# A change to a kernel

A Trainium2 kernel in raw Bass. Each change is traced through the code before it is run; then its result is given, and at the end why.

## The inputs

From the reference program:

~~~python
kernel_name = 'mk_prb_d1_jaxref_r4_5c1961'
~~~

The reference program's inputs, by name, type and shape:

~~~text
L0_attn_hidden_states: float32 [4, 1024, 256]
L0_attn_attn_norm_w: float32 [256]
L0_attn_Wq: float32 [256, 128]
L0_attn_Wk: float32 [256, 128]
L0_attn_Wv: float32 [256, 256]
L0_attn_Wg: float32 [256, 256]
L0_attn_Wgk1: float32 [256, 16]
L0_attn_Wgk2: float32 [16, 128]
L0_attn_bgk2: float32 [128]
L0_attn_gnorm_w: float32 [64]
L0_attn_Wo: float32 [256, 256]
L0_attn_mlp_norm_w: float32 [256]
L0_attn_W_gate: float32 [256, 704]
L0_attn_W_up: float32 [256, 704]
L0_attn_W_down: float32 [704, 256]
L0_ffn_norm_scale: float32 [256]
L0_ffn_w_router: float32 [8, 256]
L0_ffn_w_up: float32 [8, 1408, 256]
L0_ffn_w_down: float32 [8, 256, 704]
~~~

## The kernel

This version passes the check below. Parts that the changes do not touch are left out, as marked.

~~~python
from contextlib import ExitStack
import concourse.bass as bass
from concourse import mybir
ALU = mybir.AluOpType
ACT = mybir.ActivationFunctionType
AX = mybir.AxisListType.X
RMAX = bass.bass_isa.ReduceOp.max
F32 = mybir.dt.float32
F32R = mybir.dt.float32r
F16 = mybir.dt.float16
I32 = mybir.dt.int32
P = 128
U = 4
XS = 1024.0
WS = 8192.0
TINY = 1e-12
class Tile:
    def __init__(self, h, q):
        self.h, self.q = h, q
        self.i = h * U + q
    def back(self, k):
        d = (self.q - k) // U
        return Tile(self.h + d if d else self.h, (self.q - k) % U)
def wait(eng, sem, value):
    if isinstance(value, int) and value <= 0:
        return
    eng.wait_ge(sem, value)
def rep(ap, axis, n):
    a = ap.unsqueeze(axis)
    shape = list(a.shape)
    shape[axis] = n
    return a.to_broadcast(shape)
def program(nc, x, wqk, wvg, wgk1t, wgk2, bgk2, gnw, anw, mnw, fnw, wr, wo, wup, wdn, out):
    NTOK, D = x.shape
    NT = NTOK // P
    KD = D // P
    E = wr.shape[2]
    NH, TOPK, CH = 4, 2, 64
    DK, DV = wqk.shape[2] // 2, wvg.shape[2] // 2
    dk, dv = DK // NH, DV // NH
    QSCALE = float(dk) ** -0.5
    GSCALE = 1.0 / 16.0
    BT = 1024 // P
    R = E + 1
    NUP = wup.shape[3]
    HID = NUP // 2
    KH = (HID + P - 1) // P
    HT = HID - (KH - 1) * P
    MT = (NTOK * TOPK + E * (P - 1)) // P
    TT = NT + MT
    NSLOT = MT * P
    SL = [(0, 256), (256, 256), (512, HID - 512)]
    UPH, UPL, DNH, DNL = 0, KD * NUP, 2 * KD * NUP, 2 * KD * NUP + KH * D
    RW = DNL + KH * D
    ROW2 = NTOK + P
    assert KD == 2 and KH == 6 and NT == U * E and P == NH * dk and P == 2 * CH
    rows = nc.dram_tensor("rows", (ROW2 + NTOK, D), F32, kind="Internal").ap()
    meta = nc.dram_tensor("meta", (NSLOT, 2), I32, kind="Internal").ap()
    with ExitStack() as ctx:
        def sb(name, shape, dt=F32):
            return ctx.enter_context(nc.sbuf_tensor(name, shape, dt))
        made = {}
        def sem(name):
            if name not in made:
                made[name] = ctx.enter_context(nc.semaphore(name))
            return made[name]
        bank = [ctx.enter_context(nc.psum_tensor(f"bank{n}", [P, 512], F32)) for n in range(8)]
        ident = sb("ident", [P, P])
        ones = sb("ones", [P, P])
        tri = sb("tri", [P, P])
        fnw_sb = sb("fnw_sb", [P, KD])
# ... lines 72 to 75 left out
        ids = sb("ids", [P, TT, 2], I32)
        tab = sb("tab", [P, TT, 3])
# ... lines 78 to 81 left out
        meta_sb = sb("meta_sb", [P, MT, 2], I32)
        oneh = sb("oneh", [P, MT, E])
        iota_r = sb("iota_r", [P, E])
        ids2 = sb("ids2", [P, TT], I32)
# ... lines 86 to 90 left out
        idslot = sb("idslot", [P, U, 2], I32)
        tabslot = sb("tabslot", [P, U, 3])
        ysc = sb("ysc", [P, MT])
        xT_h = sb("xT_h", [P, 2, KD, P], F16)
        xT_l = sb("xT_l", [P, 2, KD, P], F16)
        sg = sb("sg", [P, HID])
        hid = sb("hid", [P, HID])
        hT_h = sb("hT_h", [P, KH, P], F16)
        hT_l = sb("hT_l", [P, KH, P], F16)
        yo = sb("yo", [P, U, D])
        pm = sb("pm", [P, KD])
        pmn = sb("pmn", [P, KD])
        pr = sb("pr", [P, 2])
        am = sb("am", [P, 2])
        amg = sb("amg", [P, 2])
        ia = sb("ia", [P, 2])
        am2 = sb("am2", [P, 1])
        fu = sb("fu", [P, KD])
        fd = sb("fd", [P, 1])
        wall0 = (nc.sbuf_base + 31) // 32 * 32
        wall = nc.alloc_sbuf_tensor_at("wall", [P, R, RW], F16, offset=wall0)
        assert wall0 + R * RW * 2 <= nc.sbuf_usable_end
        place = [wall0 + RW * 2]
        def over(name, shape, dt=F32):
            n = 4
            for s in shape[1:]:
                n *= s
            t = nc.alloc_sbuf_tensor_at(name, shape, dt, offset=place[0])
            place[0] += (n + 31) // 32 * 32
            assert place[0] <= wall0 + R * RW * 2
            return t
        CQ, CK, CV, CR, CO = DK, 2 * DK, 3 * DK, 3 * DK + 2 * DV, 3 * DK + 2 * DV + E
# ... lines 123 to 205 left out
        iota_e = over("iota_e", [P, E])
        iota_e8 = over("iota_e8", [P, E])
        iota_j = over("iota_j", [P, MT])
        cmp = over("cmp", [P, MT, E])
        rj = over("rj", [P, MT])
        NCST = 14 + 4 + NH + 8
        def part(r, first, n, p=P):
            return wall[0:p, bass.ds(r, 1), first:first + n].rearrange("p o n -> p (o n)")
        def up_ap(e, lo, k):
            return part(e, (UPH, UPL)[lo] + k * NUP, NUP)
        def dn_ap(e, lo):
            return part(e, (DNH, DNL)[lo], KH * D)
        def run2(eng, step):
            for q in range(U):
                step(0, q, q, 1)
            with eng.Fori(1, E - 1) as h:
                for q in range(U):
                    step(h, q, U + q, h + 1)
            for q in range(U):
                step(E - 1, q, (E - 1) * U + q, E, False)
            for q in range(U):
                step(E, q, NT + q)
            last = (TT - 1) // U
            with eng.Fori(E + 1, last) as h:
                for q in range(U):
                    step(h, q, (E + 1) * U + q)
            for i in range(last * U, TT + 4):
                step(i // U, i % U, i)
        block = ctx.enter_context(nc.Block())
        wsem = sem("weights_loaded")
        def phase1_done(eng):
            eng.wait_ge(sem("wo_done"), NT)
            eng.wait_ge(sem("n_ready"), NT)
            eng.wait_ge(sem("og1_ready"), NT)
            eng.wait_ge(sem("base_ready"), NT)
            for s in range(2):
                eng.wait_ge(sem(f"row_out{s}"), 16 * NT // 2)
                eng.wait_ge(sem(f"n_out{s}"), 16 * NT // 2)
                eng.wait_ge(sem(f"base_out{s}"), 16 * NT // 2)
        @block.sync
        def _(sp):
            for dst, src in (
                (w1r[:, :, CQ:CV], wqk.rearrange("k p n -> p k n")),
                (w1r[:, :, CV:CR], wvg.rearrange("k p n -> p k n")),
                (w1r[:, :, CR:CO], wr.rearrange("k p n -> p k n")),
                (w1r[:, :, CO:NC1], wo.rearrange("k p n -> p k n")),
                (gk1_sb[:], wgk1t), (gk2_sb[:], wgk2), (bgk[:], bgk2),
                (anw_sb[:], anw), (fnw_sb[:], fnw), (mnw_sb[:], mnw),
                (gnw_sb[0:dv, :], gnw), (gnw_sb[dv:2 * dv, :], gnw),
            ):
                sp.dma_start(dst, src).then_inc(wsem, 16)
            sp.dma_start(stage_u[:], wup[0].rearrange("k p n -> p k n")).then_inc(sem("stage_u_in"), 16)
            sp.dma_start(stage_d[:, 0:KH - 1, :], wdn[0, 0:(KH - 1) * P, :].rearrange("(c p) n -> p c n", p=P)).then_inc(sem("stage_d_in"), 16)
            sp.dma_start(stage_d[0:HT, KH - 1, :], wdn[0, (KH - 1) * P:HID, :]).then_inc(sem("stage_d_in"), 16)
            sp.wait_ge(sem("fill_ready"), 1)
            sp.dma_start(rows[NTOK:NTOK + P, :], zrow[:]).then_inc(sem("fill_out"), 16)
            def load(t):
                wait(sp, sem("xs_ready"), t.i - U + 1)
                wait(sp, sem("xr_ready"), t.i - U + 1)
                sp.dma_start(xin[:, t.q, :], x[bass.ds(t.i * P, P), :]).then_inc(sem(f"x_in{t.q}"), 16)
            def body(h, q, i):
                l = Tile(h, q)
                if i + 2 < NT:
                    load(l.back(-2))
                d = l.back(4)
                if 0 <= i - 4 < NT:
                    sp.wait_ge(sem("n_ready"), d.i + 1)
                    sp.dma_start(rows[bass.ds(d.i * P + ROW2, P), :], n_sb[:, d.q % 2, :]).then_inc(sem(f"n_out{d.q % 2}"), 16)
                    sp.wait_ge(sem("base_ready"), d.i + 1)
                    sp.dma_start(out[bass.ds(d.i * P, P), :], b_sb[:, d.q % 2, :]).then_inc(sem(f"base_out{d.q % 2}"), 16)
                if i < NT:
                    sp.wait_ge(sem("xr_ready"), l.i + 1)
                    sp.dma_start(rows[bass.ds(l.i * P, P), :], xr[:, q % 2, :]).then_inc(sem(f"row_out{q % 2}"), 16)
            def weights(e):
                sp.wait_ge(sem("up_lo"), 2 * e)
                sp.dma_start(stage_u[:], wup[bass.ds(e, 1), :, :, :].rearrange("o k p n -> p (o k) n")).then_inc(sem("stage_u_in"), 16)
                sp.wait_ge(sem("dn_lo"), e)
                sp.dma_start(stage_d[:, 0:KH - 1, :], wdn[bass.ds(e, 1), 0:(KH - 1) * P, :].rearrange("o (c p) n -> p (o c) n", p=P)).then_inc(sem("stage_d_in"), 16)
                sp.dma_start(stage_d[0:HT, KH - 1, :], wdn[bass.ds(e, 1), (KH - 1) * P:HID, :].rearrange("o p n -> (o p) n")).then_inc(sem("stage_d_in"), 16)
            load(Tile(0, 0))
            load(Tile(0, 1))
            for i in range(2 * U):
                body(i // U, i % U, i)
            with sp.Fori(2, NT // U - 1) as h:
                for q in range(U):
                    body(h, q, 2 * U + q)
            weights(1)
            for i in range(NT - U, NT + 4):
                body(i // U, i % U, i)
            with sp.Fori(2, R) as e:
                weights(e)
            for q in range(U):
                sp.wait_ge(sem(f"meta_out{q}"), 16 * NT * TOPK // U)
            sp.dma_start(meta_sb[:], meta.rearrange("(j p) c -> p j c", p=P)).then_inc(sem("meta_in"), 16)
        @block.gpsimd
        def _(pool):
            g = nc.gpsimd
            g.memset(ident[:], 0.0).then_inc(sem("cst"), 1)
            g.memset(ones[:], 1.0).then_inc(sem("cst"), 1)
            g.memset(smask[:], 1.0).then_inc(sem("cst"), 1)
            g.memset(hmask[:], 0.0).then_inc(sem("cst"), 1)
# ... lines 307 to 312 left out
            g.memset(zrow[:], 0.0).then_inc(sem("fill_ready"), 1)
            g.iota(padm[:, :, 0], pattern=[[0, MT]], base=NTOK, channel_multiplier=1).then_inc(sem("padm"), 1)
            g.memset(padm[:, :, 1], 0).then_inc(sem("padm"), 1)
            pool.wait_ge(sem("padm"), 2)
            pool.wait_ge(sem("fill_ready"), 1)
            pool.wait_ge(sem("cst"), 10)
            g.dma_start(meta.rearrange("(j p) c -> p j c", p=P), padm[:]).then_inc(sem("added"), 16)
            g.memset(stage_d[HT:P, KH - 1, :], 0.0).then_inc(sem("cst"), 1)
            pool.wait_ge(sem("cst"), 11)
            g.affine_select(out=ident[:], in_=ident[:], compare_op=ALU.not_equal, fill=1.0, base=0,
# ... lines 323 to 340 left out
            g.iota(iota_j[:], pattern=[[P, MT]], base=0, channel_multiplier=0, allow_small_or_imprecise_dtypes=True).then_inc(sem("cst"), 1)
            g.iota(ids[:, 0:NT, 0], pattern=[[P, NT]], base=ROW2, channel_multiplier=1).then_inc(sem("cst"), 1)
            g.iota(ids[:, 0:NT, 1], pattern=[[P, NT]], base=0, channel_multiplier=1).then_inc(sem("cst"), 1)
            g.memset(etab[:, 0:NT], 0).then_inc(sem("cst"), 1)
            g.iota(pairs[:, :, :, 0], pattern=[[P, NT], [0, TOPK]], base=0, channel_multiplier=1).then_inc(sem("cst"), 1)
            def allreduce(col):
                g.partition_all_reduce(am[:, col:col + 1], pr[:, col:col + 1], P, RMAX).then_inc(sem("am_up" if col == 0 else "am_dn"), 1)
            def body(h, q, i):
                l = Tile(h, q)
# ... lines 350 to 378 left out
            for i in range(2 * U):
                body(i // U, i % U, i)
                if i == 1:
                    pool.wait_ge(sem("pr_up"), 1)
                    allreduce(0)
                    pool.wait_ge(sem("pr_dn"), 1)
                    allreduce(1)
            with pool.Fori(2, NT // U) as h:
                for q in range(U):
                    body(h, q, 2 * U + q)
            for i in range(NT, NT + 4):
                body(i // U, i % U, i)
            phase1_done(pool)
            pool.wait_ge(sem("fill_out"), 16)
            pool.wait_ge(sem("added"), 16)
            pool.wait_ge(sem("slots_ready"), 2)
            def step(h, q, i, e=None, more=True):
                t = Tile(h, q)
                w = t.back(4)
                if i == NT:
                    pool.wait_ge(sem("tab_full"), 4)
                add = i >= 4 and i - 4 < TT
                if add:
                    pool.wait_ge(sem("y_ready"), w.i + 1)
                    wait(pool, sem("added"), w.i * 16 + 16)
                    g.tensor_copy(idslot[:, q, 1:2], ids2[:, bass.ds(w.i, 1)]).then_inc(sem("sid_ready"), 1)
                if i < TT:
                    wait(pool, sem("xt_done"), t.i - 3)
                    g.tensor_copy(idslot[:, q, 0:1], ids[:, bass.ds(t.i, 1), 0]).then_inc(sem("id_ready"), 1)
                if i < NT:
                    wait(pool, sem(f"meta_out{q}"), h * 16 * TOPK)
                    for k in range(TOPK):
                        g.tensor_copy(ptok[:, q, k, :], pairs[:, bass.ds(t.i, 1), k, :].rearrange("p o c -> p (o c)")).then_inc(sem("pt_ready"), 1)
                        g.tensor_copy(pslot[:, q, k:k + 1], slot_i[:, bass.ds(t.i, 1), k]).then_inc(sem("pt_ready"), 1)
                    pool.wait_ge(sem("pt_ready"), (t.i + 1) * 2 * TOPK)
                if add:
                    pool.wait_ge(sem("sid_ready"), w.i + 1)
                if e is not None and q < 2:
                    pool.wait_ge(sem("pr_up" if q == 0 else "pr_dn"), e + 1)
                if i < TT:
                    pool.wait_ge(sem("id_ready"), t.i + 1)
                    g.tensor_copy(tabslot[:, q, :], tab[:, bass.ds(t.i, 1), :].rearrange("p o c -> p (o c)")).then_inc(sem("tab_ready"), 1)
                    g.indirect_dma_start(out=xg[:, q, :], out_offset=None, in_=rows,
                                         in_offset=bass.IndirectOffsetOnAxis(ap=idslot[:, q, 0:1], axis=0)).then_inc(sem(f"x_gat{q}"), 16)
                if add:
                    g.indirect_dma_start(out=out, out_offset=bass.IndirectOffsetOnAxis(ap=idslot[:, q, 1:2], axis=0),
                                         in_=yo[:, q, :], in_offset=None, bounds_check=NTOK - 1, oob_is_err=False,
                                         compute_op=ALU.add).then_inc(sem("added"), 16)
                if i < NT:
                    for k in range(TOPK):
                        g.indirect_dma_start(out=meta, out_offset=bass.IndirectOffsetOnAxis(ap=pslot[:, q, k:k + 1], axis=0),
                                             in_=ptok[:, q, k, :], in_offset=None).then_inc(sem(f"meta_out{q}"), 16)
                if e is not None and q < 2:
                    allreduce(q)
            run2(pool, step)
            pool.wait_ge(sem("added"), 16 * TT + 16)
        @block.scalar
        def _(act):
            s = nc.scalar
            act.preload_act_table_set("natural_log_exp_and_others")
            for k in range(KD):
                act.wait_ge(sem("w1_scaled"), k + 1)
                s.activation(w1h[:, k, :], w1r[:, k, :], ACT.Copy).then_inc(sem("w1_hi"), 1)
            def hi_up(e, k):
                act.wait_ge(sem("fu_ready"), e + 1)
                s.activation(up_ap(e, 0, k), stage_u[:, k, :], ACT.Copy, scale=fu[:, k:k + 1]).then_inc(sem("up_hi"), 1)
            def hi_dn(e):
                act.wait_ge(sem("fd_ready"), e + 1)
                s.activation(dn_ap(e, 0), stage_d[:].rearrange("p c n -> p (c n)"), ACT.Copy, scale=fd[:]).then_inc(sem("dn_hi"), 1)
            def body(h, q, i):
                l = Tile(h, q)
                a, b, c, d = l.back(1), l.back(2), l.back(3), l.back(4)
                A, B, C = 0 <= i - 1 < NT, 0 <= i - 2 < NT, 0 <= i - 3 < NT
# ... lines 452 to 456 left out
                if B:
                    act.wait_ge(sem("kt_done"), b.i + 1)
                    wait(act, sem("m_done"), b.i - 1)
                    s.activation(ken[0:CH, bp, 0, :], bank[4][0:CH, P:2 * P], ACT.Copy).then_inc(sem("ken_ready"), 1)
                    s.activation(ken[CH:P, bp, 1, :], bank[4][CH:P, P:2 * P], ACT.Copy).then_inc(sem("ken_ready"), 1)
                if 0 <= i - 4 < NT:
                    act.wait_ge(sem("r2_ready"), d.i + 1)
                    wait(act, sem(f"n_out{1 - dp}"), 8 * (d.i - 1 - (1 - dp)) + 16)
                    s.activation(n_sb[:, dp, :], x2[:, dp, :], ACT.Copy, scale=r2[:, dp:dp + 1]).then_inc(sem("n_ready"), 1)
                if A:
                    act.wait_ge(sem("qk_done"), a.i + 1)
                    s.activation(au[:], bank[1][:, 0:P], ACT.Abs, bias=bgk[:]).then_inc(sem("au_ready"), 1)
                    act.wait_ge(sem("au_ready"), a.i + 1)
                    s.activation(e1[:], au[:], ACT.Exp, scale=-1.0).then_inc(sem("e1_ready"), 1)
                    act.wait_ge(sem("e1_ready"), a.i + 1)
                    wait(act, sem("gl_ready"), a.i)
                    s.activation(le[:], e1[:], ACT.Ln, bias=ones[:, 0:1]).then_inc(sem("le_ready"), 1)
                if i < NT:
                    act.wait_ge(sem("t1_done"), l.i + 1)
                    wait(act, sem("vg_done"), l.i - 1)
                    s.activation(xh[:, lp].rearrange("p k n -> p (k n)"), bank[0][:, 0:D], ACT.Copy).then_inc(sem("xh_ready"), 1)
                if C:
                    act.wait_ge(sem("t2_done"), c.i + 1)
                    wait(act, sem("wo_done"), c.i)
                    s.activation(oh_[:].rearrange("p k n -> p (k n)"), bank[6][:, 0:D], ACT.Copy).then_inc(sem("oh_ready"), 1)
                if A:
                    act.wait_ge(sem("bs_ready"), a.i + 1)
                    wait(act, sem("st_steps"), 5 * (a.i - 1))
                    s.activation(eb[:, ap, :], bs[:], ACT.Exp, scale=GSCALE).then_inc(sem("eb_ready"), 1)
                    wait(act, sem("ke_ready"), a.i)
                    s.activation(enb[:], bs[:], ACT.Exp, scale=-GSCALE).then_inc(sem("enb_ready"), 1)
                    act.wait_ge(sem("vg_done"), a.i + 1)
                    wait(act, sem("m_done"), a.i - 1)
                    wait(act, sem("o_done"), a.i - 1)
                    s.activation(v_sb[:, ap, :], bank[2][:, 0:DV], ACT.Copy).then_inc(sem("v_ready"), 1)
                    wait(act, sem("lg_ready"), a.i)
                    s.activation(eg[:], bank[2][:, DV:2 * DV], ACT.Exp, scale=-1.0).then_inc(sem("eg_ready"), 1)
                    act.wait_ge(sem("eg_ready"), a.i + 1)
                    wait(act, sem("sig_ready"), a.i)
                    s.activation(gs1[:], eg[:], ACT.Ln, bias=ones[:, 0:1]).then_inc(sem("lg_ready"), 1)
                if C:
                    act.wait_ge(sem("x2_ready"), c.i + 1)
                    s.activation(sq2[:], x2[:, cp, :], ACT.Square, accum_out=s2[:, cp:cp + 1]).then_inc(sem("s2_ready"), 1)
                if A:
                    act.wait_ge(sem("lg_ready"), a.i + 1)
                    wait(act, sem("gs_ready"), a.i)
                    s.activation(sig[:], gs1[:], ACT.Exp, scale=-1.0).then_inc(sem("sig_ready"), 1)
            for i in range(2 * U):
                body(i // U, i % U, i)
# ... lines 506 to 510 left out
            with act.Fori(2, NT // U) as h:
                for q in range(U):
                    body(h, q, 2 * U + q)
            for i in range(NT, NT + 4):
                body(i // U, i % U, i)
            act.wait_ge(sem("rt_ex"), 1)
            s.activation(ex[:].rearrange("p t e -> p (t e)"), sc2[:].rearrange("p t e -> p (t e)"), ACT.Exp).then_inc(sem("ex_ready"), 1)
            act.wait_ge(sem("rt_em2"), 1)
            s.activation(em2[:], m2[:], ACT.Exp).then_inc(sem("ex_ready"), 1)
            phase1_done(act)
            def step(h, q, i, e=None, more=True):
                t = Tile(h, q)
                u, d = t.back(1), t.back(2)
                if 0 <= i - 2 < TT:
                    act.wait_ge(sem("ht_done"), d.i + 1)
                    wait(act, sem("dn_done"), d.i)
                    s.activation(hT_h[:, 0:4, :].rearrange("p c n -> p (c n)"), bank[5][:], ACT.Copy).then_inc(sem("hth_ready"), 1)
                    s.activation(hT_h[:, 4, :], bank[6][:, 0:P], ACT.Copy).then_inc(sem("hth_ready"), 1)
                    s.activation(hT_h[0:HT, 5, :], bank[6][0:HT, P:2 * P], ACT.Copy).then_inc(sem("hth_ready"), 1)
                if i < TT:
                    act.wait_ge(sem("xt_done"), t.i + 1)
                    wait(act, sem("up_done"), 3 * (t.i - 1))
                    s.activation(xT_h[:, q % 2].rearrange("p k n -> p (k n)"), bank[0][:, 0:D], ACT.Copy, scale=XS).then_inc(sem("xth_ready"), 1)
                if 0 <= i - 1 < TT:
                    act.wait_ge(sem("tab_ready"), u.i + 1)
                    for n, (o, w) in enumerate(SL):
                        act.wait_ge(sem("up_done"), 3 * u.i + n + 1)
                        wait(act, sem("h_ready"), 3 * (u.i - 1) + n + 1)
                        s.activation(sg[:, o:o + w], bank[1 + n][:, 0:w], ACT.Silu, scale=tabslot[:, u.q, 0:1]).then_inc(sem("sg_ready"), 1)
                if e is not None:
                    if q < 2:
                        hi_up(e, q)
                    if q == 2:
                        hi_dn(e)
            run2(act, step)
        @block.vector
        def _(dve):
            v = nc.vector
            dve.wait_ge(wsem, 16 * 12)
            dve.wait_ge(sem("gk_done"), 2)
            for k in range(KD):
                v.tensor_scalar(w1r[:, k, 0:DK], bank[0][:, k * DK:(k + 1) * DK], anw_sb[:, k:k + 1], None, ALU.mult).then_inc(sem("w1_steps"), 1)
                v.tensor_scalar(w1r[:, k, CQ:CR], w1r[:, k, CQ:CR], anw_sb[:, k:k + 1], None, ALU.mult).then_inc(sem("w1_steps"), 1)
                v.tensor_scalar(w1r[:, k, CR:CO], w1r[:, k, CR:CO], fnw_sb[:, k:k + 1], None, ALU.mult).then_inc(sem("w1_steps"), 1)
                v.tensor_scalar(w1r[:, k, CO:NC1], w1r[:, k, CO:NC1], gnw_sb[:], None, ALU.mult).then_inc(sem("w1_scaled"), 1)
            for n, w in enumerate((mnw_sb, fnw_sb)):
                v.tensor_scalar(nneg[:, n, :], w[:], -1.0, None, ALU.mult).then_inc(sem("nabs_ready"), 1)
                dve.wait_ge(sem("nabs_ready"), 2 * n + 1)
                v.tensor_tensor(nabs[:, n, :], nneg[:, n, :], w[:], ALU.max).then_inc(sem("nabs_ready"), 1)
            dve.wait_ge(sem("w1_steps"), 3 * KD)
            for k in range(KD):
                dve.wait_ge(sem("w1_hi"), k + 1)
                v.tensor_tensor(w1l[:, k, :], w1r[:, k, :], w1h[:, k, :].bitcast(F32), ALU.subtract).then_inc(sem("w1_lo"), 1)
            dve.wait_ge(sem("cst"), NCST)
            def amax_up(e, n):
                dve.wait_ge(sem("stage_u_in"), (e + 1) * 16)
                v.tensor_reduce(pm[:], stage_u[:], AX, ALU.max, apply_absolute_value=True).then_inc(sem("pm_steps"), 1)
                dve.wait_ge(sem("pm_steps"), 2 * e + 1)
                v.tensor_tensor(pmn[:], pm[:], nabs[:, n, :], ALU.mult).then_inc(sem("pm_steps"), 1)
                dve.wait_ge(sem("pm_steps"), 2 * e + 2)
                v.tensor_reduce(pr[:, 0:1], pmn[:], AX, ALU.max).then_inc(sem("pr_up"), 1)
            def amax_dn(e):
                dve.wait_ge(sem("stage_d_in"), (e + 1) * 32)
                v.tensor_reduce(pr[:, 1:2], stage_d[:].rearrange("p c n -> p (c n)"), AX, ALU.max, apply_absolute_value=True).then_inc(sem("pr_dn"), 1)
            def scale_up(e, nw):
                n = sem("su_steps")
                dve.wait_ge(sem("am_up"), e + 1)
                v.tensor_scalar(amg[:, 0:1], am[:, 0:1], TINY, None, ALU.max).then_inc(n, 1)
                dve.wait_ge(n, 3 * e + 1)
                v.reciprocal(ia[:, 0:1], amg[:, 0:1]).then_inc(n, 1)
                v.tensor_scalar(ext[:, 0, bass.ds(e, 1)], amg[:, 0:1], 1.0 / (WS * XS), None, ALU.mult).then_inc(n, 1)
                dve.wait_ge(n, 3 * e + 3)
                v.tensor_scalar(fu[:], nw[:], ia[:, 0:1], WS, ALU.mult, ALU.mult).then_inc(sem("fu_ready"), 1)
                v.tensor_scalar(ext[:, 1, bass.ds(e, 1)], ia[:, 0:1], 0.5 / (WS * XS), None, ALU.mult).then_inc(sem("kap_ready"), 1)
            def scale_dn(e):
                n = sem("sd_steps")
                dve.wait_ge(sem("am_dn"), e + 1)
                v.tensor_scalar(amg[:, 1:2], am[:, 1:2], TINY, None, ALU.max).then_inc(n, 1)
                dve.wait_ge(n, 4 * e + 1)
                v.reciprocal(ia[:, 1:2], amg[:, 1:2]).then_inc(n, 1)
                v.tensor_tensor(am2[:], amg[:, 0:1], amg[:, 0:1], ALU.mult).then_inc(n, 1)
                dve.wait_ge(n, 4 * e + 3)
                v.tensor_scalar(fd[:], ia[:, 1:2], WS, None, ALU.mult).then_inc(sem("fd_ready"), 1)
                v.tensor_scalar(ext[:, 2, bass.ds(e, 1)], am2[:], amg[:, 1:2], 2.0 / WS, ALU.mult, ALU.mult).then_inc(n, 1)
            def lo_up(e, k):
                dve.wait_ge(sem("up_hi"), 2 * e + k + 1)
                v.scalar_tensor_tensor(up_ap(e, 1, k), stage_u[:, k, :], fu[:, k:k + 1], up_ap(e, 0, k), ALU.mult, ALU.subtract).then_inc(sem("up_lo"), 1)
            def lo_dn(e):
                dve.wait_ge(sem("dn_hi"), e + 1)
                v.scalar_tensor_tensor(dn_ap(e, 1), stage_d[:].rearrange("p c n -> p (c n)"), fd[:], dn_ap(e, 0), ALU.mult, ALU.subtract).then_inc(sem("dn_lo"), 1)
            def body(h, q, i):
                l = Tile(h, q)
                a, b, c = l.back(1), l.back(2), l.back(3)
                A, B, C = 0 <= i - 1 < NT, 0 <= i - 2 < NT, 0 <= i - 3 < NT
# ... lines 605 to 619 left out
                if i < NT:
                    dve.wait_ge(n, 2 * l.i + 2)
                    wait(dve, sem("sd_ready"), l.i)
                    v.tensor_scalar(ve[:, 0:1], mv[:, lp, 1:2], 1e-5, None, ALU.add).then_inc(sem("ve_ready"), 1)
                    v.tensor_scalar(ve[:, 1:2], mv[:, lp, 1:2], 1.0 + 1e-6, 1e-11, ALU.mult, ALU.add).then_inc(sem("ve_ready"), 1)
                if B:
# ... lines 626 to 678 left out
                if A:
                    dve.wait_ge(sem("eb_ready"), a.i + 1)
                    wait(dve, sem("qbd_ready"), a.i - 1)
                    wait(dve, sem("o_done"), a.i - 1)
                    v.scalar_tensor_tensor(qe[:, ap, :], bank[1][:, P:2 * P], QSCALE, eb[:, ap, :], ALU.mult, ALU.mult).then_inc(sem("qe_ready"), 1)
                    dve.wait_ge(sem("enb_ready"), a.i + 1)
                    wait(dve, sem("kt_done"), a.i - 1)
                    v.tensor_tensor(ke[:, ap, :], bank[1][:, 2 * P:3 * P], enb[:], ALU.mult).then_inc(sem("ke_ready"), 1)
                if C:
                    dve.wait_ge(sem("wo_done"), c.i + 1)
# ... lines 689 to 694 left out
                if A:
                    dve.wait_ge(sem("sig_ready"), a.i + 1)
                    wait(dve, sem("og_ready"), a.i - 1)
                    v.tensor_tensor(gs[:, ap, :], bank[2][:, DV:2 * DV], sig[:], ALU.mult).then_inc(sem("gs_ready"), 1)
            for i in range(2 * U):
                body(i // U, i % U, i)
# ... lines 701 to 717 left out
            def link(ins):
                rs[0] += 1
                ins.then_inc(sem("rt_steps"), 1)
                dve.wait_ge(sem("rt_steps"), rs[0])
            flat = lambda t: t[:].rearrange("p t e -> p (t e)")
            dve.wait_ge(sem("sc_ready"), NT)
            def pick(src, m, oh):
                link(v.tensor_reduce(m[:], src[:], AX, ALU.max))
                link(v.tensor_tensor(eqm[:], src[:], rep(m[:], 2, E), ALU.is_equal))
                link(v.scalar_tensor_tensor(key[:], eqm[:], float(-E), rep(iota_e8[:], 1, NT), ALU.mult, ALU.add))
                link(v.tensor_reduce(ix[:], key[:], AX, ALU.min))
                link(v.tensor_tensor(oh[:], rep(ix[:], 2, E), rep(iota_e[:], 1, NT), ALU.is_equal))
# ... lines 730 to 732 left out
            link(v.tensor_tensor(ohs[:], oh1[:], oh2[:], ALU.add))
            v.tensor_tensor(sc2[:], scores[:], rep(m1[:], 2, E), ALU.subtract).then_inc(sem("rt_ex"), 1)
            v.tensor_tensor(m2[:], m2[:], m1[:], ALU.subtract).then_inc(sem("rt_em2"), 1)
            dve.wait_ge(sem("px_done"), 1)
            link(v.tensor_copy(tot[:], bank[4][:, 256:512].rearrange("p (t e) -> p e t", e=E)))
# ... lines 738 to 760 left out
            link(v.tensor_scalar(rj[:], rj[:], float(E - 1), 1.0, ALU.min, ALU.add))
            v.tensor_copy(etab[:, NT:TT], rj[:]).then_inc(sem("etab_ready"), 1)
            link(v.tensor_tensor(oneh[:], rep(rj[:], 2, E), rep(iota_r[:], 1, MT), ALU.is_equal))
            dve.wait_ge(sem("kap_ready"), 1)
            dve.wait_ge(sem("sd_steps"), 4)
            for n in range(3):
                v.tensor_scalar(tab[:, 0:NT, n], ones[:, 0:NT], ext[:, n, 0:1], None, ALU.mult).then_inc(sem("tab_dense"), 1)
            link(v.tensor_copy(ids2[:, 0:NT], ids[:, 0:NT, 1]))
            amax_up(1, 1)
            phase1_done(dve)
            def step(h, q, i, e=None, more=True):
                t = Tile(h, q)
                u, d, y = t.back(1), t.back(2), t.back(3)
                if i == NT:
                    dve.wait_ge(sem("meta_in"), 16)
                    dve.wait_ge(sem("up_lo"), 2 * R)
                    dve.wait_ge(sem("kap_ready"), R)
                    dve.wait_ge(sem("sd_steps"), 4 * R)
                    prod = stage_u[:, 0, 0:MT * E].rearrange("p (j e) -> p j e", e=E)
                    for n in range(3):
                        link(v.tensor_tensor(prod, oneh[:], rep(ext[:, n, 1:R], 1, MT), ALU.mult))
                        if n < 2:
                            v.tensor_reduce(tab[:, NT:TT, n], prod, AX, ALU.add).then_inc(sem("tab_full"), 1)
                            dve.wait_ge(sem("tab_full"), n + 1)
                        else:
                            link(v.tensor_reduce(ysc[:], prod, AX, ALU.add))
                            v.tensor_tensor(tab[:, NT:TT, 2], ysc[:], meta_sb[:, :, 1].bitcast(F32), ALU.mult).then_inc(sem("tab_full"), 1)
                    v.tensor_copy(ids[:, NT:TT, 0], meta_sb[:, :, 0]).then_inc(sem("tab_full"), 1)
                    link(v.tensor_copy(ids2[:, NT:TT], meta_sb[:, :, 0]))
                if 0 <= i - 2 < TT:
                    for n, (c0, c1, rr_, b_) in enumerate(((0, 4, P, 5), (4, 5, P, 6), (5, 6, HT, 6))):
                        dve.wait_ge(sem("hth_ready"), 3 * d.i + 3)
                        f = 0 if b_ == 5 else (c0 - 4) * P
                        v.tensor_tensor(hT_l[0:rr_, c0:c1, :].rearrange("p c n -> p (c n)"), bank[b_][0:rr_, f:f + (c1 - c0) * P],
                                        hT_h[0:rr_, c0:c1, :].rearrange("p c n -> p (c n)"), ALU.subtract).then_inc(sem("htl_ready"), 1)
                if 0 <= i - 3 < TT:
                    dve.wait_ge(sem("dn_done"), y.i + 1)
                    wait(dve, sem("added"), 16 * y.i)
                    v.tensor_scalar(yo[:, y.q, :], bank[7][:, 0:D], tabslot[:, y.q, 2:3], None, ALU.mult).then_inc(sem("y_ready"), 1)
                if i < TT:
                    dve.wait_ge(sem("xth_ready"), t.i + 1)
                    v.scalar_tensor_tensor(xT_l[:, q % 2].rearrange("p k n -> p (k n)"), bank[0][:, 0:D], XS,
                                           xT_h[:, q % 2].rearrange("p k n -> p (k n)"), ALU.mult, ALU.subtract).then_inc(sem("xtl_ready"), 1)
                if e is not None:
                    if q == 0:
                        scale_up(e, fnw_sb)
                    if q == 1:
                        scale_dn(e)
                        lo_up(e, 0)
                    if q == 2:
                        lo_up(e, 1)
                    if q == 3:
                        lo_dn(e)
                if 0 <= i - 1 < TT:
                    for n, (o, w) in enumerate(SL):
                        dve.wait_ge(sem("sg_ready"), 3 * u.i + n + 1)
                        wait(dve, sem("ht_done"), u.i)
                        v.scalar_tensor_tensor(hid[:, o:o + w], bank[1 + n][:, w:2 * w], tabslot[:, u.q, 1:2], sg[:, o:o + w],
                                               ALU.mult, ALU.mult).then_inc(sem("h_ready"), 1)
                if e is not None:
                    if q == 0:
                        amax_dn(e)
                    if q == 3 and more:
                        amax_up(e + 1, 1)
            run2(dve, step)
        @block.tensor
        def _(pe):
            m = nc.tensor
            def three(outp, hi, lo, whi, wlo, first, last):
                m.matmul(outp, hi, whi, start=first, stop=False, skip_group_check=True)
                m.matmul(outp, hi, wlo, start=False, stop=False, skip_group_check=True)
                return m.matmul(outp, lo, whi, start=False, stop=last, skip_group_check=True)
            pe.wait_ge(wsem, 16 * 12)
            for k in range(KD):
                m.matmul(bank[0][:, k * DK:(k + 1) * DK], gk1_sb[:, k * P:(k + 1) * P], gk2_sb[:], start=True, stop=True).then_inc(sem("gk_done"), 1)
            pe.wait_ge(sem("cst"), NCST)
            pe.wait_ge(sem("w1_lo"), KD)
            def body(h, q, i):
                l = Tile(h, q)
                a, b, c = l.back(1), l.back(2), l.back(3)
                A, B, C = 0 <= i - 1 < NT, 0 <= i - 2 < NT, 0 <= i - 3 < NT
# ... lines 842 to 912 left out
            m.matmul(bank[4][:, 0:256], tri[:], ohs[:].rearrange("p t e -> p (t e)"), start=True, stop=True)
            m.matmul(bank[4][:, 256:512], ones[:], ohs[:].rearrange("p t e -> p (t e)"), start=True, stop=True).then_inc(sem("px_done"), 1)
            pe.wait_ge(sem("up_lo"), 2)
            pe.wait_ge(sem("dn_lo"), 1)
            def step(h, q, i, e=None, more=True):
                t = Tile(h, q)
                u, d = t.back(1), t.back(2)
                if i == NT + 1:
                    pe.wait_ge(sem("up_lo"), 2 * R)
                    pe.wait_ge(sem("dn_lo"), R)
                    pe.wait_ge(sem("etab_ready"), 1)
                if 0 <= i - 1 < TT:
                    ru = pe.value_load(etab[0:1, bass.ds(u.i, 1)], min_val=0, max_val=R - 1)
                if 0 <= i - 2 < TT:
                    rd = pe.value_load(etab[0:1, bass.ds(d.i, 1)], min_val=0, max_val=R - 1)
                if 0 <= i - 2 < TT:
                    pe.wait_ge(sem("h_ready"), 3 * d.i + 3)
                    wait(pe, sem("htl_ready"), 3 * d.i)
                    for c in range(KH):
                        w = P if c < KH - 1 else HT
                        ins = m.transpose(bank[5 + c // 4][0:w, (c % 4) * P:(c % 4 + 1) * P], hid[:, c * P:c * P + w], ident[:])
                    ins.then_inc(sem("ht_done"), 1)
                if i < TT:
                    pe.wait_ge(sem(f"x_gat{q}"), 16 * h + 16)
                    wait(pe, sem("xtl_ready"), t.i)
                    for k in range(KD):
                        ins = m.transpose(bank[0][:, k * P:(k + 1) * P], xg[:, q, k * P:(k + 1) * P], ident[:])
                    ins.then_inc(sem("xt_done"), 1)
                if 0 <= i - 1 < TT:
                    pe.wait_ge(sem("xtl_ready"), u.i + 1)
                    for n, (o, w) in enumerate(SL):
                        wait(pe, sem("h_ready"), 3 * (u.i - 1) + n + 1)
                        for k in range(KD):
                            xhi, xlo = xT_h[:, u.q % 2, k, :], xT_l[:, u.q % 2, k, :]
                            ins = three(bank[1 + n][:, 0:2 * w], xhi, xlo, part(ru, UPH + k * NUP + 2 * o, 2 * w), part(ru, UPL + k * NUP + 2 * o, 2 * w),
                                        k == 0, k == KD - 1)
                        ins.then_inc(sem("up_done"), 1)
                if 0 <= i - 2 < TT:
                    pe.wait_ge(sem("htl_ready"), 3 * d.i + 3)
                    wait(pe, sem("y_ready"), d.i)
                    for c in range(KH):
                        w = P if c < KH - 1 else HT
                        ins = three(bank[7][:, 0:D], hT_h[0:w, c, :], hT_l[0:w, c, :], part(rd, DNH + c * D, D, w), part(rd, DNL + c * D, D, w),
                                    c == 0, c == KH - 1)
                    ins.then_inc(sem("dn_done"), 1)
            run2(pe, step)
def kernel(**inputs):
# ... lines 960 to 964 left out
    B, T, D = x.shape
    chunks = lambda w: np.ascontiguousarray(w.reshape(D // P, P, w.shape[-1]))
    column = lambda w: np.ascontiguousarray(w.reshape(-1, P).T)
    H = a["attn_W_gate"].shape[1]
# ... lines 969 to 988 left out
    args = [nc.dram_tensor(f"in_{k}", v.shape, mybir.dt.from_np(v.dtype), kind="ExternalInput").ap() for k, v in arrays.items()]
    args.append(nc.dram_tensor("out_x", (B * T, D), F32, kind="ExternalOutput").ap())
# ... lines 991 to 994 left out
~~~

## The check

Each version is built for the chip and then run in the instruction-level simulator with its race detector on. The run must end, and the outputs must be finite and agree with the reference within bounds. A version can fail by a data race, a semaphore race, a deadlock, NaN or inf, wrong values, a read of memory that it has not written, or a refusal by the build. The simulator fills memory that was never written with NaN and refuses most reads of bytes that still belong to an earlier tile.

## Change 1, to the kernel above

~~~diff
--- before.py
+++ after.py
@@ -101,6 +101,7 @@
         pm = sb("pm", [P, KD])
         pmn = sb("pmn", [P, KD])
         pr = sb("pr", [P, 2])
+        prc = sb("prc", [P, 2])
         am = sb("am", [P, 2])
         amg = sb("amg", [P, 2])
         ia = sb("ia", [P, 2])
@@ -215,21 +216,21 @@
             return part(e, (UPH, UPL)[lo] + k * NUP, NUP)
         def dn_ap(e, lo):
             return part(e, (DNH, DNL)[lo], KH * D)
-        def run2(eng, step):
-            for q in range(U):
-                step(0, q, q, 1)
-            with eng.Fori(1, E - 1) as h:
+        def run2(eng, step, tail=3):
+            for i in range(2 * U):
+                step(i // U, i % U, i, i // U + 1)
+            with eng.Fori(2, E - 1) as h:
                 for q in range(U):
-                    step(h, q, U + q, h + 1)
+                    step(h, q, 2 * U + q, h + 1)
             for q in range(U):
                 step(E - 1, q, (E - 1) * U + q, E, False)
-            for q in range(U):
-                step(E, q, NT + q)
+            for i in range(NT, NT + 2 * U):
+                step(i // U, i % U, i)
             last = (TT - 1) // U
-            with eng.Fori(E + 1, last) as h:
+            with eng.Fori(E + 2, last) as h:
                 for q in range(U):
-                    step(h, q, (E + 1) * U + q)
-            for i in range(last * U, TT + 4):
+                    step(h, q, (E + 2) * U + q)
+            for i in range(last * U, TT + tail):
                 step(i // U, i % U, i)
         block = ctx.enter_context(nc.Block())
         wsem = sem("weights_loaded")
@@ -394,14 +395,16 @@
             pool.wait_ge(sem("slots_ready"), 2)
             def step(h, q, i, e=None, more=True):
                 t = Tile(h, q)
-                w = t.back(4)
+                x_, w = t.back(2), t.back(6)
                 if i == NT:
-                    pool.wait_ge(sem("tab_full"), 4)
-                add = i >= 4 and i - 4 < TT
+                    pool.wait_ge(sem("ids_full"), 2)
+                if i == NT + 2:
+                    pool.wait_ge(sem("tab_full"), 3)
+                add = 0 <= i - 6 < TT
                 if add:
                     pool.wait_ge(sem("y_ready"), w.i + 1)
                     wait(pool, sem("added"), w.i * 16 + 16)
-                    g.tensor_copy(idslot[:, q, 1:2], ids2[:, bass.ds(w.i, 1)]).then_inc(sem("sid_ready"), 1)
+                    g.tensor_copy(idslot[:, w.q, 1:2], ids2[:, bass.ds(w.i, 1)]).then_inc(sem("sid_ready"), 1)
                 if i < TT:
                     wait(pool, sem("xt_done"), t.i - 3)
                     g.tensor_copy(idslot[:, q, 0:1], ids[:, bass.ds(t.i, 1), 0]).then_inc(sem("id_ready"), 1)
@@ -413,24 +416,28 @@
                     pool.wait_ge(sem("pt_ready"), (t.i + 1) * 2 * TOPK)
                 if add:
                     pool.wait_ge(sem("sid_ready"), w.i + 1)
-                if e is not None and q < 2:
-                    pool.wait_ge(sem("pr_up" if q == 0 else "pr_dn"), e + 1)
                 if i < TT:
                     pool.wait_ge(sem("id_ready"), t.i + 1)
-                    g.tensor_copy(tabslot[:, q, :], tab[:, bass.ds(t.i, 1), :].rearrange("p o c -> p (o c)")).then_inc(sem("tab_ready"), 1)
+                if 0 <= i - 2 < TT:
+                    g.tensor_copy(tabslot[:, x_.q, :], tab[:, bass.ds(x_.i, 1), :].rearrange("p o c -> p (o c)")).then_inc(sem("tab_ready"), 1)
+                if i < TT:
                     g.indirect_dma_start(out=xg[:, q, :], out_offset=None, in_=rows,
                                          in_offset=bass.IndirectOffsetOnAxis(ap=idslot[:, q, 0:1], axis=0)).then_inc(sem(f"x_gat{q}"), 16)
                 if add:
-                    g.indirect_dma_start(out=out, out_offset=bass.IndirectOffsetOnAxis(ap=idslot[:, q, 1:2], axis=0),
-                                         in_=yo[:, q, :], in_offset=None, bounds_check=NTOK - 1, oob_is_err=False,
+                    g.indirect_dma_start(out=out, out_offset=bass.IndirectOffsetOnAxis(ap=idslot[:, w.q, 1:2], axis=0),
+                                         in_=yo[:, w.q, :], in_offset=None, bounds_check=NTOK - 1, oob_is_err=False,
                                          compute_op=ALU.add).then_inc(sem("added"), 16)
                 if i < NT:
                     for k in range(TOPK):
                         g.indirect_dma_start(out=meta, out_offset=bass.IndirectOffsetOnAxis(ap=pslot[:, q, k:k + 1], axis=0),
                                              in_=ptok[:, q, k, :], in_offset=None).then_inc(sem(f"meta_out{q}"), 16)
-                if e is not None and q < 2:
-                    allreduce(q)
-            run2(pool, step)
+                if e is not None and q in (1, 2):
+                    n = q - 1
+                    pool.wait_ge(sem("pr_up" if n == 0 else "pr_dn"), e + 1)
+                    wait(pool, sem("pr_copied"), 2 * (e - 1) + n)
+                    g.tensor_tensor(prc[:, n:n + 1], pr[:, n:n + 1], ones[:, 0:1], ALU.mult).then_inc(sem("pr_copied"), 1)
+                    allreduce(n)
+            run2(pool, step, 6)
             pool.wait_ge(sem("added"), 16 * TT + 16)
         @block.scalar
         def _(act):
@@ -520,13 +527,17 @@
             phase1_done(act)
             def step(h, q, i, e=None, more=True):
                 t = Tile(h, q)
-                u, d = t.back(1), t.back(2)
+                u, d, y = t.back(1), t.back(2), t.back(3)
                 if 0 <= i - 2 < TT:
                     act.wait_ge(sem("ht_done"), d.i + 1)
                     wait(act, sem("dn_done"), d.i)
                     s.activation(hT_h[:, 0:4, :].rearrange("p c n -> p (c n)"), bank[5][:], ACT.Copy).then_inc(sem("hth_ready"), 1)
                     s.activation(hT_h[:, 4, :], bank[6][:, 0:P], ACT.Copy).then_inc(sem("hth_ready"), 1)
                     s.activation(hT_h[0:HT, 5, :], bank[6][0:HT, P:2 * P], ACT.Copy).then_inc(sem("hth_ready"), 1)
+                if 0 <= i - 3 < TT:
+                    act.wait_ge(sem("dn_done"), y.i + 1)
+                    wait(act, sem("added"), 16 * (y.i - 2))
+                    s.activation(yo[:, y.q, :], bank[7][:, 0:D], ACT.Copy, scale=tabslot[:, y.q, 2:3]).then_inc(sem("y_ready"), 1)
                 if i < TT:
                     act.wait_ge(sem("xt_done"), t.i + 1)
                     wait(act, sem("up_done"), 3 * (t.i - 1))
@@ -538,9 +549,10 @@
                         wait(act, sem("h_ready"), 3 * (u.i - 1) + n + 1)
                         s.activation(sg[:, o:o + w], bank[1 + n][:, 0:w], ACT.Silu, scale=tabslot[:, u.q, 0:1]).then_inc(sem("sg_ready"), 1)
                 if e is not None:
-                    if q < 2:
-                        hi_up(e, q)
-                    if q == 2:
+                    if q == 0:
+                        hi_up(e, 0)
+                        hi_up(e, 1)
+                    if q == 1:
                         hi_dn(e)
             run2(act, step)
         @block.vector
@@ -771,8 +783,41 @@
             def step(h, q, i, e=None, more=True):
                 t = Tile(h, q)
                 u, d, y = t.back(1), t.back(2), t.back(3)
-                if i == NT:
+                if 0 <= i - 2 < TT:
+                    for n, (c0, c1, rr_, b_) in enumerate(((0, 4, P, 5), (4, 5, P, 6), (5, 6, HT, 6))):
+                        dve.wait_ge(sem("hth_ready"), 3 * d.i + 3)
+                        f = 0 if b_ == 5 else (c0 - 4) * P
+                        v.tensor_tensor(hT_l[0:rr_, c0:c1, :].rearrange("p c n -> p (c n)"), bank[b_][0:rr_, f:f + (c1 - c0) * P],
+                                        hT_h[0:rr_, c0:c1, :].rearrange("p c n -> p (c n)"), ALU.subtract).then_inc(sem("htl_ready"), 1)
+                if i < TT:
+                    dve.wait_ge(sem("xth_ready"), t.i + 1)
+                    v.scalar_tensor_tensor(xT_l[:, q % 2].rearrange("p k n -> p (k n)"), bank[0][:, 0:D], XS,
+                                           xT_h[:, q % 2].rearrange("p k n -> p (k n)"), ALU.mult, ALU.subtract).then_inc(sem("xtl_ready"), 1)
+                if e is not None:
+                    if q == 0:
+                        scale_up(e, fnw_sb)
+                    if q == 1:
+                        scale_dn(e)
+                        lo_up(e, 0)
+                    if q == 2:
+                        lo_dn(e)
+                if 0 <= i - 1 < TT:
+                    for n, (o, w) in enumerate(SL):
+                        dve.wait_ge(sem("sg_ready"), 3 * u.i + n + 1)
+                        wait(dve, sem("ht_done"), u.i)
+                        v.scalar_tensor_tensor(hid[:, o:o + w], bank[1 + n][:, w:2 * w], tabslot[:, u.q, 1:2], sg[:, o:o + w],
+                                               ALU.mult, ALU.mult).then_inc(sem("h_ready"), 1)
+                if e is not None:
+                    if q == 0:
+                        amax_dn(e)
+                    if q == 1:
+                        lo_up(e, 1)
+                    if q == 3 and more:
+                        amax_up(e + 1, 1)
+                if i == NT - 1:
                     dve.wait_ge(sem("meta_in"), 16)
+                    v.tensor_copy(ids[:, NT:TT, 0], meta_sb[:, :, 0]).then_inc(sem("ids_full"), 1)
+                    v.tensor_copy(ids2[:, NT:TT], meta_sb[:, :, 0]).then_inc(sem("ids_full"), 1)
                     dve.wait_ge(sem("up_lo"), 2 * R)
                     dve.wait_ge(sem("kap_ready"), R)
                     dve.wait_ge(sem("sd_steps"), 4 * R)
@@ -785,43 +830,6 @@
                         else:
                             link(v.tensor_reduce(ysc[:], prod, AX, ALU.add))
                             v.tensor_tensor(tab[:, NT:TT, 2], ysc[:], meta_sb[:, :, 1].bitcast(F32), ALU.mult).then_inc(sem("tab_full"), 1)
-                    v.tensor_copy(ids[:, NT:TT, 0], meta_sb[:, :, 0]).then_inc(sem("tab_full"), 1)
-                    link(v.tensor_copy(ids2[:, NT:TT], meta_sb[:, :, 0]))
-                if 0 <= i - 2 < TT:
-                    for n, (c0, c1, rr_, b_) in enumerate(((0, 4, P, 5), (4, 5, P, 6), (5, 6, HT, 6))):
-                        dve.wait_ge(sem("hth_ready"), 3 * d.i + 3)
-                        f = 0 if b_ == 5 else (c0 - 4) * P
-                        v.tensor_tensor(hT_l[0:rr_, c0:c1, :].rearrange("p c n -> p (c n)"), bank[b_][0:rr_, f:f + (c1 - c0) * P],
-                                        hT_h[0:rr_, c0:c1, :].rearrange("p c n -> p (c n)"), ALU.subtract).then_inc(sem("htl_ready"), 1)
-                if 0 <= i - 3 < TT:
-                    dve.wait_ge(sem("dn_done"), y.i + 1)
-                    wait(dve, sem("added"), 16 * y.i)
-                    v.tensor_scalar(yo[:, y.q, :], bank[7][:, 0:D], tabslot[:, y.q, 2:3], None, ALU.mult).then_inc(sem("y_ready"), 1)
-                if i < TT:
-                    dve.wait_ge(sem("xth_ready"), t.i + 1)
-                    v.scalar_tensor_tensor(xT_l[:, q % 2].rearrange("p k n -> p (k n)"), bank[0][:, 0:D], XS,
-                                           xT_h[:, q % 2].rearrange("p k n -> p (k n)"), ALU.mult, ALU.subtract).then_inc(sem("xtl_ready"), 1)
-                if e is not None:
-                    if q == 0:
-                        scale_up(e, fnw_sb)
-                    if q == 1:
-                        scale_dn(e)
-                        lo_up(e, 0)
-                    if q == 2:
-                        lo_up(e, 1)
-                    if q == 3:
-                        lo_dn(e)
-                if 0 <= i - 1 < TT:
-                    for n, (o, w) in enumerate(SL):
-                        dve.wait_ge(sem("sg_ready"), 3 * u.i + n + 1)
-                        wait(dve, sem("ht_done"), u.i)
-                        v.scalar_tensor_tensor(hid[:, o:o + w], bank[1 + n][:, w:2 * w], tabslot[:, u.q, 1:2], sg[:, o:o + w],
-                                               ALU.mult, ALU.mult).then_inc(sem("h_ready"), 1)
-                if e is not None:
-                    if q == 0:
-                        amax_dn(e)
-                    if q == 3 and more:
-                        amax_up(e + 1, 1)
             run2(dve, step)
         @block.tensor
         def _(pe):
~~~

### Trace

1. Hunks in order.
   - A new SBUF buffer `prc` [P, 2].
   - `run2` unrolls 2U steps in each phase, starts its loops at 2 and E+2, and takes a `tail`.
   - Pool: `x_`=back(2), `w`=back(6); waits on `ids_full` 2 and `tab_full` 3; `tabslot` filled for tile i-2; add for tile i-6; the all-reduce moves to q=1,2 with a copy into `prc` and `pr_copied`; tail 6.
   - Scalar: takes over `yo` from bank 7; `hi_up` both at q=0, `hi_dn` at q=1.
   - Vector: the `yo` block goes; `lo_dn` moves to q=2, `lo_up(e,1)` to the end of q=1; the table block moves from the start of step NT to the end of NT-1.

2. Loop indices. Bank 4 holds 256 columns of `(t e)`, so NT·E=256, with NT=4E: E=8, NT=32, R=9. By `NTOK * TOPK + E * (P - 1)`, MT=(8192+1016)//128=71 and TT=103. First phase: 0..7 with e=1,2, the loop h=2..6 with e=3..7 (tiles 8..27), then 28..31 with e=8. Second: 32..39, the loop h=10..24 (tiles 40..99), then from 100. No tile is missed. The loop bodies' Python i are 8..11 and 40..43, so no `i == NT` test fires inside a loop and `0 <= i - 6` is true. Tile(h,0).back(6) gives h-2, q=2, and h≥2 there.

3. Tails. Tail 3 ends at i=105: the scalar engine's y is 102=TT-1, and PE's d=102 came at 104. Pool tail 6 ends at 108, w=102. Increments of `added`: 16 from the padding DMA plus 16·103, equal to the final wait 16·TT+16.

4. Does the first `tabslot` copy still follow the writes of `tab`? Formerly the `pr_up` wait sat before the copy at step 0; it has moved. The copy of tile 0 is now at step 2. Step 1 (q=1, e=1) ends with `pr_up` ≥ 2, produced by `amax_up(1, 1)`, issued after the `tab_dense` writes on the vector queue. The vector engine is strict FIFO, and the link on `ids2` plus two `pm_steps` waits stand between. The order survives.

5. `tabslot` reuse. At step i slot (i-2)%4 gets tile i-2; its old tile i-6 was read by Silu, by `hid` and by the new `yo`. In the same step `y_ready` ≥ w.i+1 with w=i-6: exactly that tile. At i=6 it waits 1 for tile 0. `y_ready` follows `dn_done`, which follows the hidden-tile reads. Closed. The scalar engine reads column 2 for y after waiting `tab_ready` y.i+1 two steps earlier.

6. `yo` reuse: `wait(act, sem("added"), 16 * (y.i - 2))`. For y=4 that is 32: the padding 16 plus add 0, so slot 0 is free. In the middle, y=20: 288=16+16·17, adds 0..16. Adds are issued one at a time, each behind `added` ≥ w.i*16+16, so no two in-flight DMAs can fill this count. `idslot[:, w.q, 1:2]` is rewritten behind the same wait.

7. Bank 7: the read is a scalar `activation` with a [P,1] `scale`, legal for PSUM. PE's next group waits `y_ready` d.i, now the scalar read of d-1; the read waits `dn_done` y.i+1. No collision. Banks 5 and 6: vector waits all three `hth_ready`, and PE waits `htl_ready` 3·d.i. For `hT_l`, scalar still waits `dn_done` d.i before `hth_ready`, so the overwrite stays behind PE's reads.

8. Can the later `tab_ready` deadlock? Scalar step i needs pool step i+1. That pool step needs `y_ready` i-4 and `xt_done` i-2, both earlier. At i=4h+1 the pool must have passed the `pr_up` wait, given by vector step 4h-1. Past step 4h+2 it needs `pr_dn` from vector step 4h, whose `hid` work needs tab tile 4h-1, copied at pool step 4h+1. No cycle.

9. Does the all-reduce delay block vector? Step 4h: `scale_up` waits `am_up` from pool step 4h+1, whose requirements are `y_ready` 4h-4 and `xt_done` 4h-2, older work. `scale_dn` at 4h+1 waits `am_dn` from pool 4h+2, which needs `pr_dn` from vector 4h and `y_ready` 4h-3. `lo_up(e,0)` needs `up_hi` 2e+1 from the end of scalar step 4h; `lo_dn` at 4h+2 needs `hi_dn` at scalar 4h+1, behind `fd_ready`. `amax_up(e+1)` at q=3 needs sync's load after `up_lo` 2(e+1), met at q=1. All progress.

10. `prc`: written by a Pool multiply from `pr` and `ones`, all SBUF. Nobody reads it. Could its read of `pr` race vector's next write? Column 0: `amax_up(e+1)` follows `am_dn`, whose all-reduce was issued after `pr_copied` ≥ 2(e-1)+1. Column 1: `amax_dn(e+1)` follows `am_up` of e+1, behind `pr_copied` ≥ 2e. Both reads are explicitly ordered. For e=1 the counts are 0 and 1, for e=8 14 and 15, matching prior increments.

11. The table block at the end of step 31. `meta_in` needs all scatters through pool step 31, which need `y_ready` 26 and `xt_done` 28, already attainable. `up_lo` 18, `kap_ready` 9 and `sd_steps` 36 are met by e=8 at q≤2. `stage_u` as scratch is free then. Sync's last `weights(8)` needs `up_lo` 16 and `dn_lo` 8 only.

12. Readers of the new rows: ids at pool step 32 wait `ids_full` 2. Steps 32 and 33 copy tab tiles 30 and 31; tile 32 is copied at step 34 behind `tab_full` 3, which has precisely three increments. The writes touch NT:TT, disjoint from what the pool reads meanwhile.

13. PE: experts are needed from i=33, with waits `up_lo` 18, `dn_lo` 9, `etab_ready`. Weight regions e≥1 share bytes with phase-1 buffers; every writer passed `phase1_done`. The layout of the left-out buffers is not printed, but their writers' gate is unchanged.

14. Space: `prc` itself is 8 bytes per partition, placed before `wall`; the total cannot be formed from the printed lines.

15. Weighing: no fault found. The riskiest new accesses are the scalar write of `yo`, closed by `added` ≥ 16·(y.i-2), and the delayed `tabslot` write, closed by `y_ready` ≥ w.i+1. The residue is space and left-out lines. The forecast is a pass.

Verdict before the run: it passes the check (chance of passing: 90 in 100).

### Result

The version deadlocked.

~~~text
DeadlockException: Deadlock detected!
simulate(): machine quiescent with 5 timeline(s) still parked — deadlock:
  Core 0: DVE waits for ACT, ACT waits for PL, PL waits for DVE.
  The program has branches, so an instruction said to be still to come may never run.
  Core 0: DVE is stuck at I-4827 (EventSemaphore, just before kernel.py:808): sg_ready (Sem200) is 90 and must be >= 91. ACT I-2815 (Activation, kernel.py:550) would add 1, but comes 1 instruction after I-2814, where ACT is stuck; 50 more instructions would add to it.
  Core 0: ACT is stuck at I-2814 (EventSemaphore, just before kernel.py:550): tab_ready (Sem155) is 30 and must be >= 31. PL I-1449 (TensorCopy, kernel.py:422) would add 1, but comes 4 instructions after I-1443, where PL is stuck; 16 more instructions would add to it.
  Core 0: PL is stuck at I-1443 (EventSemaphore, just before kernel.py:407): ids_full (Sem160) is 0 and must be >= 2. DVE I-4836 (TensorCopy, kernel.py:819) would add 1, but comes 6 instructions after I-4827, where DVE is stuck; 1 more instruction would add to it.
  Core 0: SP is stuck at I-13117 (EventSemaphore, just after kernel.py:300): barrier_Pool_Activation_PE_DVE_SP_release (Sem97) is 0 and must be >= 1. PL I-13120 (EventSemaphore) would add 4, but comes 186 instructions after I-1443, where PL is stuck.
  Core 0: PE is stuck at I-9439 (EventSemaphore, just before kernel.py:941): h_ready (Sem199) is 90 and must be >= 93. DVE I-4828 (TensorScalarPtr, kernel.py:808) would add 1, but comes 1 instruction after I-4827, where DVE is stuck; 50 more instructions would add to it.
~~~

## Trying a fix

The message shows a ring. DVE waits for `sg_ready` 91=3·30+1, the `hid` work of tile 30 in step 31. ACT waits for `tab_ready` 31, tile 30's row. The changed Pool step copies row i-2, so tile 30 is copied in step 32, but Pool stands at that step's new `ids_full` 2 wait. Both `ids_full` increments come in the `i == NT - 1` block, which stands behind the same `hid` work. A repair can supply `ids_full` before that work. SP is already past the `meta_in` load, so `meta_sb` can be copied earlier. Moving the two copies on the vector queue keeps Pool's order and waits. The `tab_full` wait at step 34 closes no such ring: its block needs only the row copied at step 32.

~~~diff
--- before.py
+++ after.py
@@ -802,4 +802,8 @@
                     if q == 2:
                         lo_dn(e)
+                if i == NT - 1:
+                    dve.wait_ge(sem("meta_in"), 16)
+                    v.tensor_copy(ids[:, NT:TT, 0], meta_sb[:, :, 0]).then_inc(sem("ids_full"), 1)
+                    v.tensor_copy(ids2[:, NT:TT], meta_sb[:, :, 0]).then_inc(sem("ids_full"), 1)
                 if 0 <= i - 1 < TT:
                     for n, (o, w) in enumerate(SL):
@@ -816,7 +820,4 @@
                         amax_up(e + 1, 1)
                 if i == NT - 1:
-                    dve.wait_ge(sem("meta_in"), 16)
-                    v.tensor_copy(ids[:, NT:TT, 0], meta_sb[:, :, 0]).then_inc(sem("ids_full"), 1)
-                    v.tensor_copy(ids2[:, NT:TT], meta_sb[:, :, 0]).then_inc(sem("ids_full"), 1)
                     dve.wait_ge(sem("up_lo"), 2 * R)
                     dve.wait_ge(sem("kap_ready"), R)
~~~

The `meta_in` wait needs the scatters through Pool step 31, which ask for `y_ready` 26 and `xt_done` 28, both older than vector step 31. Pool step 32 then passes, copies tile 30's row, and `hid` and the table block follow, giving `tab_full` 3 for step 34. Counts and space stay the same, and the copied rows NT:TT are disjoint from rows being read. The remaining risk is a fault in the second phase, which the failed run never reached. Chance of passing: 90 in 100.

The patched version passed the check.

The run confirms that the deadlock is gone and that the rest of the change passes with this order; the patched version was not run on a chip. The patch cures the fault. It adds one order: `hid` of tile 30 now stands behind `meta_in`. The Pool wait at `NT` is another place to mend: within that step only the `ids` read needs it, since the new `ids2` rows are first read at step 38, so the copy of tile 30's row need not stand behind it. "needs only the row copied at step 32" is false: the block also waits for `up_lo`, `kap_ready` and `sd_steps`.

## Why change 1 failed

The rule comes from the code: an in-order queue never reaches an increment placed behind a wait that needs that increment. In the starting kernel Pool copied each tile's scales in that tile's own step, so tile 31's were out before Pool waited at `NT`, and the tables were built at the start of vector step `NT`. A chip would hang too: the Trainium skill, in "Debugging Trainium Hangs", names unsatisfiable semaphore waits as a cause.

The trace in hindsight. Step 8 is the one that failed. It said of the pool step after scalar's "That pool step needs `y_ready` i-4 and `xt_done` i-2, both earlier", and ended "No cycle". Besides these it followed only the `pr_up` and `pr_dn` waits, and left out the one-time wait at the top of pool step 32.

Step 11 then listed what the table block needs (`meta_in`, `up_lo`, `kap_ready`, `sd_steps`) but left out the vector work ahead of it in the same step: `dve.wait_ge(sem("sg_ready"), 3 * u.i + n + 1)` for u=30.

Step 12 had both halves in view, "ids at pool step 32 wait `ids_full` 2" and that step 32 copies tile 30, yet checked only that the new rows are written before they are read and do not overlap what Pool reads meanwhile, not whether the wait could be met. Step 15's "no fault found" falls with them. The patched version keeps the counts of steps 2, 3 and 6, and they hold.

To carry over. When a change delays a producer by some steps or moves a one-time block to another step, trace the boundary steps on every queue in issue order. Include each one-time wait and all work ahead of the block that signals it; the steady-state trace does not cover them.
